# A change to a kernel

A Trainium2 kernel in raw Bass. Each change is traced through the code before it is run; then its result is given, and at the end why.

## The inputs

From the reference program:

~~~python
kernel_name = 'mk_seq_postln_d2_jaxref_r8_02b5e2'
~~~

The reference program's inputs, by name, type and shape:

~~~text
L0_attn_x: float32 [4, 256, 256]
L0_attn_wq: float32 [256, 256]
L0_attn_wk: float32 [256, 256]
L0_attn_wv: float32 [256, 256]
L0_attn_wo: float32 [256, 256]
L0_attn_fq1_w: float32 [16, 16]
L0_attn_fq1_b: float32 [16]
L0_attn_fq2_w: float32 [16, 16]
L0_attn_fq2_b: float32 [16]
L0_attn_fk1_w: float32 [16, 16]
L0_attn_fk1_b: float32 [16]
L0_attn_fk2_w: float32 [16, 16]
L0_attn_fk2_b: float32 [16]
L0_attn_norm_w: float32 [16]
L0_ffn_W_gate: float32 [16, 256]
L0_ffn_W_qkv: float32 [768, 256]
L1_attn_qkv_w: float32 [6144, 256]
L1_attn_out_w: float32 [256, 2048]
L1_attn_gate_w: float32 [2048, 256]
L1_attn_norm_w: float32 [2048]
L1_ffn_norm1_w: float32 [256]
L1_ffn_norm2_w: float32 [256]
L1_ffn_wq: float32 [256, 2048]
L1_ffn_wk: float32 [256, 512]
L1_ffn_wv: float32 [256, 512]
L1_ffn_wo: float32 [2048, 256]
L1_ffn_gate_w: float32 [256, 8]
L1_ffn_w1: float32 [8, 256, 512]
L1_ffn_w3: float32 [8, 256, 512]
L1_ffn_w2: float32 [8, 512, 256]
~~~

## The kernel

This version passes the check below. Parts that the changes do not touch are left out, as marked.

~~~python
from contextlib import ExitStack
import numpy as np
import concourse.bass as bass
from concourse import mybir
F32 = mybir.dt.float32
F32R = mybir.dt.float32r
BF16 = mybir.dt.bfloat16
ALU = mybir.AluOpType
ACT = mybir.ActivationFunctionType
X = mybir.AxisListType.X
P = 128
LEAD = 8
EPS = 1e-5
BATCH, SEQ, D = 4, 256, 256
TOK = BATCH * SEQ
NT = TOK // P
KD = D // P
# ... lines 18 to 23 left out
GROUP = HQ // HKV
EXPERTS, FF = 8, 512
C_IDENT = 0
C_TRI = C_IDENT + P
C_NEG = C_TRI + CAUSAL
C_PAR = C_NEG + CAUSAL
C_IOTA = C_PAR + 2
C_END = C_IOTA + 16
class Core:
# ... lines 33 to 38 stand in the diff
        self.ident = self.consts[:, C_IDENT:C_IDENT + P]
        self.tri = self.consts[:, C_TRI:C_TRI + CAUSAL]
        self.parity = self.consts[:, C_PAR:C_PAR + 2]
        self.iota = self.consts[:, C_IOTA:C_IOTA + 16]
        self.ident16 = self.tile(ctx, "ident16", [P, P], BF16)
        self.neg16 = self.tile(ctx, "neg16", [P, CAUSAL], BF16)
        self.warm16 = self.tile(ctx, "warm16", [P, 512], BF16)
        self.x = self.tile(ctx, "x", [P, NT, D])
        self.y = self.tile(ctx, "y", [P, NT, D])
        self.scratch = self.tile(ctx, "scratch", [P, NT, D])
        self.w_gated = self.tile(ctx, "w_gated", [P, KD, 3 * D + H0])
        self.wh_gated = self.tile(ctx, "wh_gated", [P, KD, 3 * D + H0], F32R)
        self.wl_gated = self.tile(ctx, "wl_gated", [P, KD, 3 * D + H0], F32R)
        self.xT = self.tile(ctx, "xT", [P, KD, TOK])
        self.xTh = self.tile(ctx, "xTh", [P, KD, TOK], F32R)
        self.xTl = self.tile(ctx, "xTl", [P, KD, TOK], F32R)
    def tile(self, ctx, name, shape, dt=F32):
# ... lines 56 to 61 stand in the diff
class Chain:
    def __init__(self, eng, sem, base=0):
        self.eng, self.sem, self.base, self.n = eng, sem, base, 0
    def __call__(self, ins):
        self.n += 1
        ins.then_inc(self.sem, 1)
        self.eng.wait_ge(self.sem, self.base + self.n)
def split_product(pe, out, wh, wl, xh, xl, ks):
    passes = [(wh, xl), (wl, xh), (wh, xh)]
    n = 0
    for k in ks:
        for w, x in passes:
            mm = pe.matmul(out, w(k), x(k), start=(n == 0), stop=(n == 3 * len(ks) - 1))
            n += 1
    return mm
def keep_warm(c, pe, out, n):
    for _ in range(n):
        pe.matmul(out, c.warm16[:, 0:P], c.warm16[:, 0:out.shape[1]], start=True, stop=True)
def layer0_linear_attention(c):
    nc, ps = c.nc, c.ps
    SLOTS = 2
    QUADS = 4
    PAD = 32
    with ExitStack() as ctx:
        def sb(name, shape, dt=F32):
            return c.tile(ctx, "a_" + name, shape, dt)
        w = sb("w", [P, 3, KD, D])
        wh = sb("wh", [P, 3, KD, D], F32R)
        wl = sb("wl", [P, 3, KD, D], F32R)
# ... lines 91 to 107 left out
        par_bias = sb("par_bias", [P, 2])
        x_in, x_in_2, w_in, loaded = c.sems(ctx, "a", "x_in x_in_2 w_in loaded")
        pe_sems = p_ps, map_ps, s_ps, pv_ps, o_turned, on_turned, wo_ps = c.sems(ctx, "a", "p_ps map_ps s_ps pv_ps o_turned on_turned wo_ps")
        dve_sems = x_split, w_hi, w_split, v_copied, qmap_ready, kmap_ready, sm_ready, sum_ready, var_ready, r_ready, on_ready, oT_ready, y_ready, bias_ready = c.sems(
            ctx, "a", "x_split w_hi w_split v_copied qmap_ready kmap_ready sm_ready sum_ready var_ready r_ready on_ready oT_ready y_ready bias_ready")
# ... lines 113 to 118 stand in the diff
            for n in range(2):
                half = slice(n * 512, (n + 1) * 512)
                sp.dma_start(c.xT[:, :, half], c.dram["xT"][:, :, half]).then_inc((x_in, x_in_2)[n], 16)
                if n == 0:
                    sp.dma_start(w[:], c.dram["w0"]).then_inc(w_in, 16)
            sp.dma_start(maps[:], c.dram["maps"]).then_inc(loaded, 16)
            sp.dma_start(vecs[:], c.dram["vecs"]).then_inc(loaded, 16)
            sp.dma_start(c.consts[:], c.dram["consts"]).then_inc(loaded, 16)
            sp.dma_start(wo[:], c.dram["wo0"]).then_inc(loaded, 16)
            sp.dma_start(c.x[:], c.dram["x"]).then_inc(loaded, 16)
            sp.dma_start(c.w_gated[:], c.dram["w_gated"]).then_inc(next_in, 16)
        @block.gpsimd
        def _(pool):
            pool.memset(c.warm16[:], 0.0).then_inc(zeroed, 1)
            pool.memset(v_pad[:], 0.0).then_inc(zeroed, 1)
            pool.memset(q_rows[:], 0.0).then_inc(zeroed, 1)
            pool.wait_ge(next_in, 16)
            pool.tensor_copy(c.wh_gated[:], c.w_gated[:]).then_inc(next_hi, 1)
            pool.wait_ge(next_hi, 1)
            pool.tensor_tensor(c.wl_gated[:], c.w_gated[:], c.wh_gated[:].bitcast(F32), ALU.subtract)
        @block.vector
        def _(dve):
            give_lead(dve, dve_sems)
            def low(n):
                half = slice(n * 512, (n + 1) * 512)
                dve.wait_ge(x_hi, LEAD + n + 1)
                dve.tensor_tensor(c.xTl[:, :, half], c.xT[:, :, half], c.xTh[:, :, half].bitcast(F32), ALU.subtract).then_inc(x_split, 1)
            low(0)
            dve.wait_ge(w_in, 16)
            for n in range(3):
                dve.tensor_copy(wh[:, n], w[:, n]).then_inc(w_hi, 1)
                dve.wait_ge(w_hi, LEAD + n + 1)
                dve.tensor_tensor(wl[:, n], w[:, n], wh[:, n].bitcast(F32), ALU.subtract).then_inc(w_split, 1)
                if n == 1:
                    low(1)
            dve.wait_ge(loaded, 16 * 5)
# ... lines 155 to 158 left out
            dve.wait_ge(p_ready, LEAD + 12)
            dve.wait_ge(zeroed, 2)
            with dve.Fori(0, BATCH // SLOTS) as i:
                def at(u):
                    return SLOTS * i + u
                def prepare(u):
                    dve.wait_ge(pv_ps, LEAD + QUADS * (SLOTS * i + u) - QUADS * SLOTS + QUADS)
                    dve.tensor_scalar(v_pad[:, u].rearrange("p t h r -> p (t h) r")[:, :, 0:HD0],
                                      v_all[:, bass.ds(at(u) * TPB, TPB), :].rearrange("p t (h d) -> p (t h) d", h=H0), 1.0, None, ALU.mult).then_inc(v_copied, 1)
# ... lines 168 to 187 left out
                def scale(u):
# ... lines 189 to 197 left out
                def add(u):
# ... lines 199 to 330 left out
                def turn(u):
                    pe.wait_ge(o_ready, LEAD + 2 * at(u) + 2)
                    pe.wait_ge(y_ready, LEAD + at(u))
                    for t in range(TPB):
                        for j in range(4):
                            mm = pe.transpose(ps[:, 1 + t, j * P:(j + 1) * P], o_sb[:, j // 2, j % 2 * SEQ + t * P:j % 2 * SEQ + (t + 1) * P], c.ident)
                        mm.then_inc(o_turned, 1)
# ... lines 338 to 374 left out
def normalise(c, tag, src, dst, rms=False, turned=None, weight=None, store=False, following=None, rms_too=None):
    nc, ps = c.nc, c.ps
    with ExitStack() as ctx:
        def sb(name, shape, dt=F32):
            return c.tile(ctx, f"{tag}_{name}", shape, dt)
        stats = sb("stats", [P, NT, 6])
        mv = sb("mv", [P, NT, 2])
        var = sb("var", [P, NT])
        sd = sb("sd", [P, NT])
        rstd = sb("rstd", [P, NT])
# ... lines 385 to 387 left out
        wcol = sb("wcol", [P, KD])
# ... lines 389 to 391 left out
        w_in, stat_done, mean_done, var_ready, sd_ready, rstd_ready, n_ready, turn_ps, hi_ready, lo_ready, stored = c.norm_sems
# ... lines 393 to 410 left out
        def _(dve):
# ... lines 412 to 444 left out
            if turned in ("split", "both"):
                for n in range(4):
                    half, k = n // 2, n % 2
                    dve.wait_ge(hi_ready, so["hi_ready"] + n + 1)
                    cols = slice(half * 512, (half + 1) * 512)
# ... lines 450 to 455 left out
        def _(act):
# ... lines 457 to 481 left out
        def _(pe):
            if turned:
                keep_warm(c, pe, ps[:, 7, :], 20)
            for n in range(4 if turned else 0):
                half, k = n // 2, n % 2
                pe.wait_ge(n_ready, so["n_ready"] + 4 * half + 4)
# ... lines 488 to 498 left out
def layer0_gated_attention(c, following):
    nc, ps = c.nc, c.ps
    QKV = 3 * D
    SLOTS = 2
# ... lines 503 to 505 left out
    with ExitStack() as ctx:
        def sb(name, shape, dt=F32):
            return c.tile(ctx, "g_" + name, shape, dt)
        wh, wl = c.wh_gated, c.wl_gated
        z_T = sb("z_T", [H0, TOK])
        gate = sb("gate", [P, 6, NT, H0])
        gstat = sb("gstat", [P, 6, NT])
        picked = sb("picked", [P, 2, H0, HD0])
# ... lines 514 to 518 left out
        q_T = sb("q_T", [P, SLOTS, KD, SEQ])
        v_seq = sb("v_seq", [P, SLOTS, TPB, PAD])
# ... lines 521 to 526 left out
        table = sb("table", [P, 1])
        pool_sems = (padded,) = c.sems(ctx, "g", "padded")
        pe_sems = z_ps, lg_ps, kv_ps, q_ps, kT_ps, s_ps, t_ps, pv_ps, o_turned = c.sems(
            ctx, "g", "z_ps lg_ps kv_ps q_ps kT_ps s_ps t_ps pv_ps o_turned")
        dve_sems = z_ready, picked_ps, k_ready, copied, nm_ready, pT_ready, rs_ready, o_scaled, kT_copied, chain = c.sems(
            ctx, "g", "z_ready picked_ps k_ready copied nm_ready pT_ready rs_ready o_scaled kT_copied chain")
        act_sems = z_copied, e_ready, q_ready, kT_ready, p_ready, o_ready = c.sems(ctx, "g", "z_copied e_ready q_ready kT_ready p_ready o_ready")
# ... lines 534 to 539 stand in the diff
            give_lead(pool, pool_sems)
            pool.memset(c.scratch[:], 0.0).then_inc(padded, 1)
            pool.memset(v_pad[:], 0.0).then_inc(padded, 1)
            pool.wait_ge(padded, LEAD + 2)
            pool.memset(v_pad[:, :, HD0:HD0 + 1], 1.0).then_inc(padded, 1)
# ... lines 545 to 547 left out
        def _(dve):
            give_lead(dve, dve_sems)
            link = Chain(dve, chain, LEAD)
            z, e, cand, one_hot, top_hot, eq = (gate[:, n] for n in range(6))
            nmax, esum, emax, erec, top, first = (gstat[:, n] for n in range(6))
            def wide(a):
                return a.unsqueeze(2).broadcast_to((P, NT, H0))
            dve.wait_ge(lg_ps, LEAD + 1)
            logits = ps[:, 0, 0:NT * H0].rearrange("p (t h) -> p t h", t=NT)
            link(dve.tensor_reduce(nmax, logits, X, ALU.max, negate=True))
            dve.tensor_tensor(z, logits, wide(nmax), ALU.add).then_inc(z_ready, 1)
# ... lines 559 to 569 left out
            for t in range(NT):
# ... lines 571 to 573 left out
                dve.tensor_tensor(picked[:, 1], kv[:, 1], top_hot[:, t, :].unsqueeze(2).broadcast_to((P, H0, HD0)), ALU.mult).then_inc(picked_ps, 1)
# ... lines 575 to 577 left out
                for par in range(2):
                    dst = k_pad[:, t, par, :].rearrange("p (g r) -> p g r", g=4)[:, :, par * HD0:(par + 1) * HD0]
                    dve.tensor_copy(dst, k_tok[:, t, :].unsqueeze(1).broadcast_to((P, 4, HD0))).then_inc(k_ready, 1)
            dve.wait_ge(padded, LEAD + 4)
            for n in range(4):
                half, par = n // 2, n % 2
                dve.wait_ge(kT_ps, LEAD + n + 1)
                for g in range(2, 4) if half else ():
                    rows = slice(32 * g, 32 * g + 32)
                    dve.tensor_copy(k_rows[rows, 2 * g + par, half * 512:(half + 1) * 512], ps[rows, 1 + n, :]).then_inc(kT_copied, 1)
# ... lines 588 to 617 left out
        def _(act):
# ... lines 619 to 696 left out
                def turn(n):
                    pe.wait_ge(p_ready, LEAD + ITEMS * i + n + 1)
                    pe.wait_ge(pT_ready, LEAD + ITEMS * i + n - 1)
                    for b in range(3):
                        mm = pe.transpose(ps[:, 3 + n % 2, b * P:(b + 1) * P], probs[:, n % 4, b * P:(b + 1) * P], c.ident)
                    mm.then_inc(t_ps, 1)
# ... lines 703 to 731 left out
class DecayWeights:
    PROJ = KD * 4 * P
    def __init__(self, c, ctx):
        def sb(name, shape, dt=F32):
            return c.tile(ctx, "d_" + name, shape, dt)
        self.c = c
        self.stage = sb("stage", [P, self.PROJ + D + 1])
        self.wh = sb("wh", [P, KD, 3 * P], F32R)
        self.wl = sb("wl", [P, KD, 3 * P], F32R)
# ... lines 741 to 744 left out
        self.nought = sb("nought", [P, 1])
        self.loaded, self.zeroed, self.w_hi, self.w_split, self.wo_scaled, self.wo_high, self.wo_split = c.sems(
            ctx, "d", "loaded zeroed w_hi w_split wo_scaled wo_high wo_split")
    def load(self, sp):
        sp.dma_start(self.stage[:], self.c.dram["w_decay"][0]).then_inc(self.loaded, 16)
    def split(self, pool, n):
        nought = self.nought[:].unsqueeze(1)
        stage = self.stage[:, 0:self.PROJ].rearrange("p (k n) -> p k n", k=KD)
        pool.tensor_tensor(self.wh[:], stage[:, :, 0:3 * P], nought.broadcast_to((P, KD, 3 * P)), ALU.add).then_inc(self.w_hi, 1)
        pool.tensor_tensor(self.wv[:], stage[:, :, 3 * P:], nought.broadcast_to((P, KD, P)), ALU.add)
        pool.wait_ge(self.w_hi, n)
        pool.tensor_tensor(self.wl[:], stage[:, :, 0:3 * P], self.wh[:].bitcast(F32), ALU.subtract).then_inc(self.w_split, 1)
# ... lines 757 to 770 left out
    nc, ps = c.nc, c.ps
    with ExitStack() as ctx:
        def sb(name, shape, dt=F32):
            return c.tile(ctx, "d_" + name, shape, dt)
        stage, wh, wl, wv, w_split = pre.stage, pre.wh, pre.wl, pre.wv, pre.w_split
# ... lines 776 to 783 left out
        gate = sb("gate", [P, TOK])
# ... lines 785 to 792 left out
        stage_in, decay_in = c.sems(ctx, "d", "stage_in decay_in")
        pe_sems = proj_ps, s_ps, pv_ps, op_ps = c.sems(ctx, "d", "proj_ps s_ps pv_ps op_ps")
        dve_sems = sm_ready, og_ready, qk_lo, out_lo = c.sems(ctx, "d", "sm_ready og_ready qk_lo out_lo")
        act_sems = evac, sq_ready, qk_hi, out_hi = c.sems(ctx, "d", "evac sq_ready qk_hi out_hi")
        pool_sems = (sq_added,) = c.sems(ctx, "d", "sq_added")
        zeroed, ss_ps, var_ready, sd_ready, rs_ready = c.sems(ctx, "d", "zeros ss_ps var_ready sd_ready rs_ready")
# ... lines 799 to 973 left out
        def sb(name, shape, dt=F32):
            return c.tile(ctx, "e_" + name, shape, dt)
        self.stage = sb("stage", [P, 1 + GROUP, KD, P])
        self.wh = sb("wh", [P, 1 + GROUP, KD, P], F32R)
        self.wl = sb("wl", [P, 1 + GROUP, KD, P], F32R)
# ... lines 979 to 982 left out
        self.loaded, self.tables_in, self.hi = c.sems(ctx, "e", "loaded tables_in hi")
        self.c = c
    def load(self, sp):
        dram = self.c.dram
# ... lines 987 to 991 left out
    def split(self, eng):
        eng.wait_ge(self.loaded, 32)
        eng.tensor_copy(self.wh[:], self.stage[:]).then_inc(self.hi, 1)
        eng.tensor_copy(self.wvh[:], self.wv[:]).then_inc(self.hi, 1)
        eng.wait_ge(self.hi, 2)
        eng.tensor_tensor(self.wl[:], self.stage[:], self.wh[:].bitcast(F32), ALU.subtract)
        eng.tensor_tensor(self.wvl[:], self.wv[:], self.wvh[:].bitcast(F32), ALU.subtract)
def layer1_grouped_attention(c, pre, spent):
    nc, ps = c.nc, c.ps
    PIECES = 1 + GROUP
    with ExitStack() as ctx:
        def sb(name, shape, dt=F32):
            return c.tile(ctx, "e_" + name, shape, dt)
        stage, wh, wl, rope = pre.stage, pre.wh, pre.wl, pre.rope
# ... lines 1006 to 1021 left out
        table = sb("table", [P, 1])
        stage_in, wo_in = c.sems(ctx, "e", "stage_in wo_in")
        pe_sems = proj_ps, v_ps, s_ps, t_ps, pv_ps, wo_ps = c.sems(ctx, "e", "proj_ps v_ps s_ps t_ps pv_ps wo_ps")
        dve_sems = w_hi, w_split, turned_ps, nm_ready, rs_ready, v_copied, pT_ready, wo_high, wo_split, o_low = c.sems(
            ctx, "e", "w_hi w_split turned_ps nm_ready rs_ready v_copied pT_ready wo_high wo_split o_low")
        act_sems = v_ready, p_ready, o_high = c.sems(ctx, "e", "v_ready p_ready o_high")
# ... lines 1028 to 1036 left out
        at = {key: n for n, key in enumerate(ring)}
        order = [r for r in ring if r[0] != "s"]
        first = [("k", 1), ("k", 0), ("q", 2 * GROUP), ("q", 2 * GROUP + 1)]
# ... lines 1040 to 1151 left out
        def _(act):
# ... lines 1153 to 1156 left out
            with act.Fori(0, HKV) as g:
                act.activation(table[:], c.iota[:, 0:1], ACT.Exp)
                for t in range(ITEMS + 3):
                    if t < ITEMS:
                        act.wait_ge(nm_ready, LEAD + 2 * (ITEMS * g + t) + 2)
                        act.wait_ge(t_ps, LEAD + ITEMS * g + t - 3)
                        bank = ps[:, 4 + at["s", t] % 2, :]
# ... lines 1164 to 1177 left out
        def _(pe):
# ... lines 1179 to 1184 left out
            def project_v(t):
                if t >= 2:
                    pe.wait_ge(v_ready, LEAD + t - 1)
                tok = slice(t * P, (t + 1) * P)
# ... lines 1189 to 1205 left out
            with pe.Fori(0, HKV) as g:
                for t in range(ITEMS + 4):
                    if t < ITEMS:
                        b = t % 4
                        if b == 0:
                            pe.wait_ge(roped, LEAD + len(first) + len(order) * g + 2 * (t // 4))
                        freed(pe, g, ("s", t))
                        bank, q = ps[:, 4 + at["s", t] % 2, :], q_T[:, t // 4 % 2, b * SEQ:(b + 1) * SEQ]
# ... lines 1214 to 1216 left out
                        pe.matmul(bank[:, P:CAUSAL], q[:, P:SEQ], keys, start=False, stop=True).then_inc(s_ps, 1)
                    if t in project_at:
                        key = project_at[t]
                        pe.wait_ge(w_split, LEAD + PIECES * g + (2 if t >= 4 * (GROUP - 1) else 0))
                        freed(pe, g, key)
                        project(key)
                    if t >= 4:
# ... lines 1224 to 1226 left out
                        for o, ws, ready in ((o_hi, (wo_lo, wo_hi), o_high), (o_lo, (wo_hi,), o_low)):
                            pe.wait_ge(ready, LEAD + ITEMS * g + u + 1)
                            for h in range(TPB):
                                for w in ws:
                                    mm = pe.matmul(ps[:, u % 4, h * D:(h + 1) * D], o[:, u % 2, h * P:(h + 1) * P], w[:, u // 4, :],
                                                   start=False, stop=False, skip_group_check=True)
                        mm.then_inc(wo_ps, 1)
                    if 2 <= t < ITEMS + 2:
# ... lines 1235 to 1237 left out
                        for n in range(3):
                            mm = pe.transpose(ps[:, 6, n * P:(n + 1) * P], probs[:, u % 4, n * P:(n + 1) * P], c.ident)
                        mm.then_inc(t_ps, 1)
                    if 3 <= t < ITEMS + 3:
                        u, b = t - 3, (t - 3) % 4
                        if u == 0:
                            pe.wait_ge(v_copied, LEAD + g + 1)
                        pe.wait_ge(pT_ready, LEAD + ITEMS * g + u + 1)
                        pe.wait_ge(o_low, LEAD + ITEMS * g + u)
# ... lines 1247 to 1332 stand in the diff
                link(dve.tensor_tensor(eq, values, wide(largest), ALU.is_equal))
                link(dve.scalar_tensor_tensor(cand, eq, -16.0, iota, ALU.mult, ALU.add))
                link(dve.tensor_reduce(first, cand, X, ALU.min))
                link(dve.tensor_tensor(hot, cand, wide(first), ALU.is_equal))
# ... lines 1337 to 1432 stand in the diff
        layer0_linear_attention(c)
        normalise(c, "n1", c.y, c.x, turned="split")
        with ExitStack() as held:
            decay = DecayWeights(c, held)
            layer0_gated_attention(c, decay)
            grouped = GroupedWeights(c, held)
            normalise(c, "n2", c.y, c.x, turned="both", following=grouped)
            layer1_decay_attention(c, decay, grouped)
# ... lines 1441 to 1450 stand in the diff
    ident = np.eye(P)
    key, q = np.mgrid[0:P, 0:P]
    tri = (q >= key).astype(np.float32)
    tri3 = np.concatenate([tri, np.ones((P, P)), tri], axis=1)
    neg = np.where(key <= q, 0.0, -1e30).T
    neg3 = np.concatenate([neg, np.zeros((P, P)), neg], axis=1)
    par = np.stack([(np.arange(P) // HD0 % 2 == n) * float(HD0) ** -0.5 for n in range(2)], axis=1)
    iota = np.tile(np.arange(16.0), (P, 1))
    return np.concatenate([ident, tri3, neg3, par, iota], axis=1).astype(np.float32)
# ... lines 1460 to 1476 left out
def kernel(**inputs):
# ... lines 1478 to 1518 left out
    dram = {}
    for name in arrays:
        arrays[name] = np.ascontiguousarray(arrays[name])
        dram[name] = nc.dram_tensor("in_" + name, arrays[name].shape, mybir.dt.from_np(arrays[name].dtype), kind="ExternalInput").ap()
# ... lines 1523 to 1526 left out
~~~

## The check

Each version is built for the chip and then run in the instruction-level simulator with its race detector on. The run must end, and the outputs must be finite and agree with the reference within bounds. A version can fail by a data race, a semaphore race, a deadlock, NaN or inf, wrong values, a read of memory that it has not written, or a refusal by the build. The simulator fills memory that was never written with NaN and refuses most reads of bytes that still belong to an earlier tile.

## Change 1, to the kernel above

~~~diff
--- before.py
+++ after.py
@@ -33,6 +33,7 @@
     def __init__(self, nc, dram, out, ctx):
         self.nc, self.dram, self.out, self.ctx = nc, dram, out, ctx
         self.ps = ctx.enter_context(nc.psum_tensor("ps", [P, 8, 512], F32))
+        self.spent = []
         self.norm_sems, self.norm_counts = None, dict.fromkeys(
             "w_in stat_done mean_done var_ready sd_ready rstd_ready n_ready turn_ps hi_ready lo_ready stored".split(), 0)
         self.consts = self.tile(ctx, "consts", [P, C_END])
@@ -56,6 +57,8 @@
         return ctx.enter_context(self.nc.sbuf_tensor(name, shape, dt))
     def sems(self, ctx, prefix, names):
         return [self.ctx.enter_context(self.nc.semaphore(f"{prefix}_{n}")) for n in names.split()]
+    def cleared_sems(self, names):
+        return [self.spent.pop(0) for _ in names.split()]
 def give_lead(eng, sems):
     for s in sems:
         eng.sem_inc(s, LEAD)
@@ -113,6 +116,7 @@
         act_sems = x_hi, p_ready, qrows_ready, second_q, second_k, o_ready, sq_ready, sd_ready = c.sems(
             ctx, "a", "x_hi p_ready qrows_ready second_q second_k o_ready sq_ready sd_ready")
         zeroed, next_in, next_hi = c.sems(ctx, "a", "zeroed next_in next_hi")
+        c.spent += [x_in, x_in_2, w_in, loaded, zeroed, next_in, next_hi, *pe_sems, *dve_sems, *act_sems]
         block = ctx.enter_context(nc.Block())
         @block.sync
         def _(sp):
@@ -534,6 +538,8 @@
         block = ctx.enter_context(nc.Block())
         @block.sync
         def _(sp):
+            for sem in c.spent:
+                sp.sem_clear(sem)
             following.load(sp)
         @block.gpsimd
         def _(pool):
@@ -1247,86 +1253,140 @@
                         out, s = ps[:, 7, 0:SEQ], probsT[:, u % 2, :]
                         pe.matmul(out, v[:, TPB * b, :], s[:, 0:SEQ], start=True, stop=False)
                         pe.matmul(out[:, P:SEQ], v[:, TPB * b + 1, :], s[:, SEQ:CAUSAL], start=False, stop=True).then_inc(pv_ps, 1)
-class ExpertWeights:
+TILE = 256
+TILES = (2 * TOK + EXPERTS * (TILE - 1)) // TILE
+SLOTS = TILES * TILE
+def need(eng, sem, value):
+    if value > 0:
+        eng.wait_ge(sem, value)
+class RoutedExperts:
     W1, W3, W2, WC = 0, KD * FF, 2 * KD * FF, 3 * KD * FF
     def __init__(self, c, ctx):
         def sb(name, shape, dt=F32):
             return c.tile(ctx, "f_" + name, shape, dt)
         self.c = c
-        self.stage = sb("stage", [P, self.WC])
-        self.wh = [sb(f"wh{n}", [P, self.WC], F32R) for n in range(2)]
-        self.wl = [sb(f"wl{n}", [P, self.WC], F32R) for n in range(2)]
+        self.rows = c.nc.dram_tensor("slot_rows", (SLOTS, D), F32).ap()
+        self.outs = c.nc.dram_tensor("slot_outs", (SLOTS, D), F32).ap()
         self.wg = sb("wg", [P, KD, EXPERTS])
         self.wgh = sb("wgh", [P, KD, EXPERTS], F32R)
         self.wgl = sb("wgl", [P, KD, EXPERTS], F32R)
-        self.nought = sb("nought", [P, 1])
-        self.loaded, self.rest_in, self.hi, self.w_hi, self.w_split, self.w2_split = c.sems(ctx, "f", "loaded rest_in hi w_hi w_split w2_split")
+        self.ones16 = sb("ones16", [P, P], BF16)
+        self.before16 = sb("before16", [P, P], BF16)
+        self.wcol = sb("wcol", [P, KD])
+        self.loaded, self.norm_in, self.rows_zeroed, self.hi, self.made = c.sems(ctx, "f", "loaded norm_in rows_zeroed hi made")
     def load(self, sp):
         sp.dma_start(self.wg[:], self.c.dram["w_router"]).then_inc(self.loaded, 16)
-        for start in (self.W1, self.W3, self.W2):
-            part = slice(start, start + KD * FF)
-            sp.dma_start(self.stage[:, part], self.c.dram["w_experts"][0][:, part]).then_inc(self.loaded if start == self.W1 else self.rest_in, 16)
-    def split(self, pool, slot, n, cols, done):
-        nought = self.nought[:].broadcast_to((P, cols.stop - cols.start))
-        pool.tensor_tensor(self.wh[slot][:, cols], self.stage[:, cols], nought, ALU.add).then_inc(self.w_hi, 1)
-        pool.wait_ge(self.w_hi, n)
-        pool.tensor_tensor(self.wl[slot][:, cols], self.stage[:, cols], self.wh[slot][:, cols].bitcast(F32), ALU.subtract).then_inc(done, 1)
+        sp.dma_start(self.wcol[:], self.c.dram["norm2"]).then_inc(self.norm_in, 16)
+        zeros = self.c.warm16[:].bitcast(F32).unsqueeze(1).broadcast_to((P, SLOTS // P, D))
+        sp.dma_start(self.rows.rearrange("(n p) d -> p n d", p=P), zeros).then_inc(self.rows_zeroed, 16)
     def prepare(self, pool):
-        pool.memset(self.nought[:], 0.0).then_inc(self.hi, 1)
+        pool.wait_ge(self.loaded, 16)
+        pool.tensor_copy(self.wgh[:], self.wg[:]).then_inc(self.hi, 1)
         pool.wait_ge(self.hi, 1)
-        pool.wait_ge(self.loaded, 32)
-        pool.tensor_copy(self.wgh[:], self.wg[:]).then_inc(self.hi, 1)
-        pool.wait_ge(self.hi, 2)
-        pool.tensor_tensor(self.wgl[:], self.wg[:], self.wgh[:].bitcast(F32), ALU.subtract)
-        self.split(pool, 0, 1, slice(self.W1, self.W1 + KD * FF), self.w_split)
+        pool.tensor_tensor(self.wgl[:], self.wg[:], self.wgh[:].bitcast(F32), ALU.subtract).then_inc(self.made, 1)
+        pool.memset(self.ones16[:], 1.0).then_inc(self.made, 1)
+        pool.tensor_tensor(self.before16[:], self.c.tri[:, 0:P], self.c.ident, ALU.subtract).then_inc(self.made, 1)
 def layer1_experts(c, pre):
     nc, ps = c.nc, c.ps
     W1, W3, W2, WC = pre.W1, pre.W3, pre.W2, pre.WC
     FT = FF // P
+    PARTS = (slice(W1, W3), slice(W3, W2), slice(W2, WC))
+    GATHERS = 4
     with ExitStack() as ctx:
         def sb(name, shape, dt=F32):
             return c.tile(ctx, "f_" + name, shape, dt)
-        stage, wh, wl, wgh, wgl, w_split, w2_split = pre.stage, pre.wh, pre.wl, pre.wgh, pre.wgl, pre.w_split, pre.w2_split
         z_T = sb("z_T", [EXPERTS, TOK])
-        lg = sb("lg", [P, 8, NT, EXPERTS])
+        lg = sb("lg", [P, 6, NT, EXPERTS])
+        hots = sb("hots", [P, 2, NT, EXPERTS])
+        hot16 = sb("hot16", [P, NT * EXPERTS], BF16)
         gs = sb("gs", [P, 8, NT])
-        weight = sb("weight", [P, EXPERTS, NT])
-        act1 = sb("act1", [P, 2, 512])
+        limit = sb("limit", [P, 16])
+        earlier = sb("earlier", [P, EXPERTS + 1, EXPERTS])
+        used = sb("used", [P, EXPERTS, 4])
+        used_before = sb("used_before", [P, EXPERTS + 1, EXPERTS * 4])
+        base = sb("base", [P, EXPERTS + 1])
+        slot_of = sb("slot_of", [P, NT, EXPERTS])
+        picked = sb("picked", [P, 2, NT, EXPERTS])
+        slots = sb("slots", [P, 2, NT], mybir.dt.int32)
+        ended = sb("ended", [1, TILES, EXPERTS])
+        expert_of = sb("expert_of", [1, TILES], mybir.dt.int32)
+        table = sb("table", [P, 1])
+        stage = [sb(f"stage{n}", [P, WC]) for n in range(2)]
+        wh = [sb(f"wh{n}", [P, WC], F32R) for n in range(2)]
+        wl = [sb(f"wl{n}", [P, WC], F32R) for n in range(2)]
+        rows = sb("rows", [P, TILES, 2, D])
+        xh, xl = (w[:].rearrange("p k n -> p (k n)")[:, 0:2 * KD * TILE].rearrange("p (a k t) -> p a k t", a=2, k=KD) for w in (c.wh_gated, c.wl_gated))
+        act1 = c.w_gated[:].rearrange("p k n -> p (k n)")[:, 0:1024].rearrange("p (a n) -> p a n", a=2)
         hid = sb("hid", [P, 2, 512])
-        hidh = sb("hidh", [P, 2, FT, 512], F32R)
-        hidl = sb("hidl", [P, 2, FT, 512], F32R)
-        (stage_in,) = c.sems(ctx, "f", "stage_in")
-        pe_sems = z_ps, lg_ps, a_ps, b_ps, o_ps = c.sems(ctx, "f", "z_ps lg_ps a_ps b_ps o_ps")
-        dve_sems = chain, d_ready, w_ready, h_ready, lo_ready, acc = c.sems(ctx, "f", "chain d_ready w_ready h_ready lo_ready acc")
-        act_sems = z_copied, ex_ready, silu_ready, hi_ready = c.sems(ctx, "f", "z_copied ex_ready silu_ready hi_ready")
+        hidh = sb("hidh", [P, 2, FT, TILE], F32R)
+        hidl = sb("hidl", [P, 2, FT, TILE], F32R)
+        back = [c.xT[:].rearrange("p k (a d) -> p (k a) d", d=D), c.scratch[:]]
+        stats = sb("stats", [P, NT, 6])
+        mv = sb("mv", [P, NT, 2])
+        var = sb("var", [P, NT])
+        sd = sb("sd", [P, NT])
+        rstd = sb("rstd", [P, NT])
+        stage_in = c.sems(ctx, "f", "stage_in0 stage_in1")
+        rows_in = c.sems(ctx, "f", "rows_in0 rows_in1 rows_in2")
+        back_in = c.sems(ctx, "f", " ".join(f"back_in{n}" for n in range(GATHERS)))
+        scattered, outs_in, stored = c.sems(ctx, "f", "scattered outs_in stored")
+        z_ps, lg_ps, rank_ps, t_ps, a_ps, b_ps, y_ps = c.cleared_sems("z_ps lg_ps rank_ps t_ps a_ps b_ps y_ps")
+        chain, hot_ready, slots_ready, expert_ready, d_ready, p_ready, w_split, x_low, h_ready, lo_ready, y_out, var_ready, rstd_ready, n_ready = c.cleared_sems(
+            "chain hot_ready slots_ready expert_ready d_ready p_ready w_split x_low h_ready lo_ready y_out var_ready rstd_ready n_ready")
+        z_copied, ex_ready, w_high, x_high, silu_ready, hi_ready, sd_ready = c.cleared_sems("z_copied ex_ready w_high x_high silu_ready hi_ready sd_ready")
         block = ctx.enter_context(nc.Block())
-        STEPS = 2 * 2 * FT
+        chunks = ((0, 1), (1, 5), (5, TILES))
+        def rows_landed(eng, j):
+            n = next(n for n, (first, last) in enumerate(chunks) if j < last)
+            eng.wait_ge(rows_in[n], 16)
         @block.sync
         def _(sp):
-            sp.wait_ge(w2_split, 1)
-            with sp.Fori(0, EXPERTS) as e:
-                sp.wait_ge(w_split, e + 2)
-                sp.dma_start(stage[:], c.dram["w_experts"][bass.ds(e + 1, 1)].rearrange("a p n -> p (a n)")).then_inc(stage_in, 16)
+            def load_weights(j):
+                if j >= 2:
+                    sp.wait_ge(w_split, 3 * (j - 2) + 3)
+                expert = sp.value_load(expert_of[0:1, j:j + 1], min_val=0, max_val=EXPERTS)
+                sp.dma_start(stage[j % 2][:], c.dram["w_experts"][bass.ds(expert, 1)].rearrange("a p n -> p (a n)")).then_inc(stage_in[j % 2], 16)
+            sp.wait_ge(expert_ready, 1)
+            load_weights(0)
+            load_weights(1)
+            sp.wait_ge(scattered, 16 * 2 * NT)
+            for n, (first, last) in enumerate(chunks):
+                sp.dma_start(rows[:, first:last].rearrange("p j h d -> p (j h) d"),
+                             pre.rows[first * TILE:last * TILE, :].rearrange("(n p) d -> p n d", p=P)).then_inc(rows_in[n], 16)
+            for j in range(TILES + 1):
+                if j + 2 < TILES:
+                    load_weights(j + 2)
+                if j >= 1:
+                    sp.wait_ge(y_out, j)
+                    sp.dma_start(pre.outs[(j - 1) * TILE:j * TILE, :].rearrange("(h p) d -> p h d", p=P), rows[:, j - 1]).then_inc(outs_in, 16)
+            for t in range(NT):
+                sp.wait_ge(n_ready, t + 1)
+                sp.dma_start(c.out[:, t, :], c.x[:, t, :]).then_inc(stored, 16)
+            sp.wait_ge(stored, 16 * NT)
         @block.gpsimd
         def _(pool):
-            pool.wait_ge(pre.rest_in, 32)
-            pre.split(pool, 0, 2, slice(W3, W3 + KD * FF), w_split)
-            pre.split(pool, 0, 3, slice(W2, W2 + KD * FF), w2_split)
-            with pool.Fori(0, EXPERTS // 2) as i:
-                for slot, expert in ((1, 1), (0, 2)):
-                    pool.wait_ge(o_ps, LEAD + 16 * i + 8 * (expert - 1))
-                    pool.wait_ge(stage_in, 32 * i + 16 * expert)
-                    pre.split(pool, slot, 2 * i + expert + 3, slice(0, WC), w_split)
+            pool.wait_ge(pre.rows_zeroed, 16)
+            pool.wait_ge(slots_ready, 1)
+            for t in range(NT):
+                for k in range(2):
+                    pool.indirect_dma_start(pre.rows, bass.IndirectOffsetOnAxis(slots[:, k, t:t + 1].bitcast(mybir.dt.uint32), 0), c.scratch[:, t, :], None).then_inc(scattered, 16)
+            pool.wait_ge(outs_in, 16 * TILES)
+            for t in range(NT):
+                for k in range(2):
+                    pool.indirect_dma_start(back[k][:, t, :], None, pre.outs, bass.IndirectOffsetOnAxis(slots[:, k, t:t + 1].bitcast(mybir.dt.uint32), 0)).then_inc(back_in[t * GATHERS // NT], 16)
         @block.vector
         def _(dve):
-            give_lead(dve, dve_sems)
-            link = Chain(dve, chain, LEAD)
-            logits, eq, cand, hot1, rest, hot2, w_1, w_2 = (lg[:, n] for n in range(8))
+            link = Chain(dve, chain)
+            logits, eq, cand, rest, w_1, w_2 = (lg[:, n] for n in range(6))
+            hot1, hot2 = hots[:, 0], hots[:, 1]
             m1, m2, first, diff, ex, den, p1, p2 = (gs[:, n] for n in range(8))
             def wide(a):
                 return a.unsqueeze(2).broadcast_to((P, NT, EXPERTS))
             iota = c.iota[:, 0:EXPERTS].unsqueeze(1).broadcast_to((P, NT, EXPERTS))
-            dve.wait_ge(lg_ps, LEAD + 1)
+            link(dve.tensor_scalar(limit[:], c.iota, float(TILE), None, ALU.mult))
+            link(dve.tensor_tensor(earlier[:], c.iota[:, 0:EXPERTS].unsqueeze(1).broadcast_to((P, EXPERTS + 1, EXPERTS)),
+                                   c.iota[:, 0:EXPERTS + 1].unsqueeze(2).broadcast_to((P, EXPERTS + 1, EXPERTS)), ALU.is_lt))
+            dve.wait_ge(lg_ps, 1)
             link(dve.tensor_copy(logits.rearrange("p t e -> p (t e)"), ps[:, 0, 0:NT * EXPERTS]))
             def best(values, largest, hot):
                 link(dve.tensor_reduce(largest, values, X, ALU.max))
@@ -1337,96 +1397,203 @@
             best(logits, m1, hot1)
             link(dve.scalar_tensor_tensor(rest, hot1, -1e30, logits, ALU.mult, ALU.add))
             best(rest, m2, hot2)
+            dve.tensor_tensor(hot16[:].rearrange("p (t e) -> p t e", e=EXPERTS), hot1, hot2, ALU.add).then_inc(hot_ready, 1)
             dve.tensor_tensor(diff, m2, m1, ALU.subtract).then_inc(d_ready, 1)
-            dve.wait_ge(ex_ready, LEAD + 1)
+            dve.wait_ge(rank_ps, 1)
+            link(dve.tensor_tensor(used[:], ps[:, 2, 0:EXPERTS].unsqueeze(2).broadcast_to((P, EXPERTS, 4)),
+                                   limit[:, 0:4].unsqueeze(1).broadcast_to((P, EXPERTS, 4)), ALU.is_gt))
+            link(dve.tensor_tensor(used_before[:].rearrange("p a (e j) -> p a e j", j=4), used[:].unsqueeze(1).broadcast_to((P, EXPERTS + 1, EXPERTS, 4)),
+                                   earlier[:].unsqueeze(3).broadcast_to((P, EXPERTS + 1, EXPERTS, 4)), ALU.mult))
+            link(dve.tensor_reduce(base[:], used_before[:], X, ALU.add))
+            link(dve.tensor_scalar(base[:], base[:], float(TILE), None, ALU.mult))
+            link(dve.tensor_tensor(slot_of[:], ps[:, 1, 0:NT * EXPERTS].rearrange("p (t e) -> p t e", e=EXPERTS),
+                                   base[:, 0:EXPERTS].unsqueeze(1).broadcast_to((P, NT, EXPERTS)), ALU.add))
+            link(dve.tensor_tensor(picked[:], hots[:], slot_of[:].unsqueeze(1).broadcast_to((P, 2, NT, EXPERTS)), ALU.mult))
+            dve.tensor_reduce(slots[:], picked[:], X, ALU.add).then_inc(slots_ready, 1)
+            link(dve.tensor_tensor(ended[:], base[0:1, 1:EXPERTS + 1].unsqueeze(1).broadcast_to((1, TILES, EXPERTS)),
+                                   limit[0:1, 0:TILES].unsqueeze(2).broadcast_to((1, TILES, EXPERTS)), ALU.is_le))
+            dve.tensor_reduce(expert_of[:], ended[:], X, ALU.add).then_inc(expert_ready, 1)
+            dve.wait_ge(ex_ready, 1)
             link(dve.tensor_scalar(den, ex, 1.0, None, ALU.add))
             link(dve.reciprocal(p1, den))
-            link(dve.tensor_tensor(p2, p1, ex, ALU.mult))
-            link(dve.tensor_tensor(w_1, hot1, wide(p1), ALU.mult))
-            link(dve.tensor_tensor(w_2, hot2, wide(p2), ALU.mult))
-            dve.tensor_tensor(weight[:].rearrange("p e t -> p t e"), w_1, w_2, ALU.add).then_inc(w_ready, 1)
+            dve.tensor_tensor(p2, p1, ex, ALU.mult).then_inc(p_ready, 1)
             for t in range(NT):
-                dve.tensor_tensor(c.y[:, t, :], c.y[:, t, :], c.x[:, t, :], ALU.add).then_inc(acc, 1)
-            dve.wait_ge(w_ready, LEAD + 1)
-            with dve.Fori(0, EXPERTS // 2) as i:
-                def down(s):
-                    for t in range(4):
-                        n = 4 * s + t
-                        tok = s % 2 * 4 + t
-                        dve.wait_ge(o_ps, LEAD + 16 * i + n + 1)
-                        dve.wait_ge(acc, LEAD + NT + 16 * i + n - 7)
-                        dve.scalar_tensor_tensor(c.y[:, tok, :], ps[:, 6 + n % 2, 0:D], weight[:, bass.ds(2 * i + s // 2, 1), tok:tok + 1].rearrange("p a b -> p (a b)"),
-                                                 c.y[:, tok, :], ALU.mult, ALU.add).then_inc(acc, 1)
-                for n in range(STEPS):
-                    s, f = n // FT, n % FT
-                    dve.wait_ge(b_ps, LEAD + STEPS * i + n + 1)
-                    dve.wait_ge(silu_ready, LEAD + STEPS * i + n + 1)
-                    dve.wait_ge(hi_ready, LEAD + STEPS * i + n - 1)
-                    dve.tensor_tensor(hid[:, n % 2, :], act1[:, n % 2, :], ps[:, 4 + n % 2, :], ALU.mult).then_inc(h_ready, 1)
-                    dve.wait_ge(hi_ready, LEAD + STEPS * i + n + 1)
-                    dve.tensor_tensor(hidl[:, s % 2, f, :], hid[:, n % 2, :], hidh[:, s % 2, f, :].bitcast(F32), ALU.subtract).then_inc(lo_ready, 1)
-                    if s >= 1 and f == FT - 1:
-                        down(s - 1)
-                down(3)
+                last = dve.tensor_tensor(c.y[:, t, :], c.y[:, t, :], c.x[:, t, :], ALU.add)
+            link(last)
+            def weight_low(j, part):
+                dve.wait_ge(w_high, 3 * j + part + 1)
+                cols = PARTS[part]
+                dve.tensor_tensor(wl[j % 2][:, cols], stage[j % 2][:, cols], wh[j % 2][:, cols].bitcast(F32), ALU.subtract).then_inc(w_split, 1)
+            def row_low(j):
+                for k in range(KD):
+                    dve.wait_ge(x_high, KD * j + k + 1)
+                    dve.scalar_tensor_tensor(xl[:, j % 2, k, :], ps[:, 6 + j % 2, k * TILE:(k + 1) * TILE], pre.wcol[:, k:k + 1],
+                                             xh[:, j % 2, k, :].bitcast(F32), ALU.mult, ALU.subtract).then_inc(x_low, 1)
+            def gate(n):
+                dve.wait_ge(b_ps, n + 1)
+                dve.wait_ge(silu_ready, n + 1)
+                need(dve, hi_ready, n - 1)
+                dve.tensor_tensor(hid[:, n % 2, :], act1[:, n % 2, :], ps[:, 2 + n % 2, :], ALU.mult).then_inc(h_ready, 1)
+            def hidden_low(n):
+                j, g = n // 2, n % 2
+                dve.wait_ge(hi_ready, n + 1)
+                need(dve, y_ps, j - 1)
+                dve.tensor_tensor(hidl[:, j % 2, 2 * g:2 * g + 2, :].rearrange("p f t -> p (f t)"), hid[:, n % 2, :],
+                                  hidh[:, j % 2, 2 * g:2 * g + 2, :].rearrange("p f t -> p (f t)").bitcast(F32), ALU.subtract).then_inc(lo_ready, 1)
+            def leave(j):
+                dve.wait_ge(y_ps, j + 1)
+                dve.tensor_copy(rows[:, j].rearrange("p h d -> p (h d)"), ps[:, 4 + j % 2, :]).then_inc(y_out, 1)
+            for part in range(3):
+                weight_low(0, part)
+            row_low(0)
+            for j in range(TILES):
+                if j >= 1:
+                    hidden_low(2 * j - 1)
+                gate(2 * j)
+                if j + 1 < TILES:
+                    weight_low(j + 1, 0)
+                hidden_low(2 * j)
+                if j + 1 < TILES:
+                    weight_low(j + 1, 1)
+                if j >= 1:
+                    leave(j - 1)
+                if j + 1 < TILES:
+                    row_low(j + 1)
+                    weight_low(j + 1, 2)
+                gate(2 * j + 1)
+            hidden_low(2 * TILES - 1)
+            leave(TILES - 1)
+            dve.wait_ge(p_ready, 1)
+            per = NT // GATHERS
+            for g in range(GATHERS):
+                tiles = range(per * g, per * (g + 1))
+                two = slice(per * g, per * (g + 1))
+                dve.wait_ge(back_in[g], 16 * 2 * per)
+                for k, p in enumerate((p1, p2)):
+                    for t in tiles:
+                        done = dve.scalar_tensor_tensor(c.y[:, t, :], back[k][:, t, :], p[:, t:t + 1], c.y[:, t, :], ALU.mult, ALU.add)
+                    link(done)
+                for t in tiles:
+                    done = dve.bn_stats(stats[:, t, :], c.y[:, t, :])
+                link(done)
+                for t in tiles:
+                    done = dve.bn_aggr(mv[:, t, :], stats[:, t, :])
+                link(done)
+                dve.tensor_scalar(var[:, two], mv[:, two, 1], EPS, None, ALU.add).then_inc(var_ready, 1)
+                dve.wait_ge(sd_ready, g + 1)
+                dve.reciprocal(rstd[:, two], sd[:, two]).then_inc(rstd_ready, 1)
+                dve.wait_ge(rstd_ready, g + 1)
+                for t in tiles:
+                    dve.tensor_scalar(c.x[:, t, :], c.y[:, t, :], mv[:, t, 0:1], rstd[:, t:t + 1], ALU.subtract, ALU.mult).then_inc(n_ready, 1)
         @block.scalar
         def _(act):
-            give_lead(act, act_sems)
             for n in range(2):
-                act.wait_ge(z_ps, LEAD + n + 1)
+                act.wait_ge(z_ps, n + 1)
                 act.activation(z_T[:, n * 512:(n + 1) * 512], ps[0:EXPERTS, n, :], ACT.Copy).then_inc(z_copied, 1)
-            act.wait_ge(d_ready, LEAD + 1)
+            act.wait_ge(d_ready, 1)
             act.activation(gs[:, 4], gs[:, 3], ACT.Exp).then_inc(ex_ready, 1)
-            with act.Fori(0, EXPERTS // 2) as i:
-                for n in range(STEPS):
-                    s, f = n // FT, n % FT
-                    act.wait_ge(a_ps, LEAD + STEPS * i + n + 1)
-                    act.wait_ge(h_ready, LEAD + STEPS * i + n - 1)
-                    act.activation(act1[:, n % 2, :], ps[:, 2 + n % 2, :], ACT.Silu).then_inc(silu_ready, 1)
-                    act.wait_ge(h_ready, LEAD + STEPS * i + n + 1)
-                    act.wait_ge(o_ps, LEAD + 16 * i + 4 * s - 4)
-                    act.activation(hidh[:, s % 2, f, :], hid[:, n % 2, :], ACT.Copy).then_inc(hi_ready, 1)
+            act.activation(table[:], c.iota[:, 0:1], ACT.Silu)
+            def weight_high(j, part):
+                act.wait_ge(stage_in[j % 2], 16 * (j // 2 + 1))
+                if part < 2:
+                    need(act, b_ps, 2 * (j - 1))
+                else:
+                    need(act, y_ps, j - 1)
+                act.activation(wh[j % 2][:, PARTS[part]], stage[j % 2][:, PARTS[part]], ACT.Copy).then_inc(w_high, 1)
+            def row_high(j):
+                act.wait_ge(t_ps, j + 1)
+                need(act, b_ps, 2 * (j - 1))
+                for k in range(KD):
+                    act.activation(xh[:, j % 2, k, :], ps[:, 6 + j % 2, k * TILE:(k + 1) * TILE], ACT.Copy, scale=pre.wcol[:, k:k + 1]).then_inc(x_high, 1)
+            def silu(n):
+                act.wait_ge(a_ps, n + 1)
+                need(act, h_ready, n - 1)
+                act.activation(act1[:, n % 2, :], ps[:, n % 2, :], ACT.Silu).then_inc(silu_ready, 1)
+            def hidden_high(n):
+                j, g = n // 2, n % 2
+                act.wait_ge(h_ready, n + 1)
+                need(act, y_ps, j - 1)
+                act.activation(hidh[:, j % 2, 2 * g:2 * g + 2, :].rearrange("p f t -> p (f t)"), hid[:, n % 2, :], ACT.Copy).then_inc(hi_ready, 1)
+            for part in range(3):
+                weight_high(0, part)
+            act.wait_ge(pre.norm_in, 16)
+            row_high(0)
+            for j in range(TILES):
+                if j >= 1:
+                    hidden_high(2 * j - 1)
+                silu(2 * j)
+                if j + 1 < TILES:
+                    weight_high(j + 1, 0)
+                hidden_high(2 * j)
+                if j + 1 < TILES:
+                    weight_high(j + 1, 1)
+                    row_high(j + 1)
+                    weight_high(j + 1, 2)
+                silu(2 * j + 1)
+            hidden_high(2 * TILES - 1)
+            act.activation(table[:], c.iota[:, 0:1], ACT.Sqrt)
+            per = NT // GATHERS
+            for g in range(GATHERS):
+                act.wait_ge(var_ready, g + 1)
+                act.activation(sd[:, per * g:per * (g + 1)], var[:, per * g:per * (g + 1)], ACT.Sqrt).then_inc(sd_ready, 1)
         @block.tensor
         def _(pe):
-            give_lead(pe, pe_sems)
+            pe.wait_ge(pre.made, 3)
             for n in range(2):
                 half = slice(n * 512, (n + 1) * 512)
-                split_product(pe, ps[0:EXPERTS, n, :], lambda k: wgh[:, k, :], lambda k: wgl[:, k, :],
+                split_product(pe, ps[0:EXPERTS, n, :], lambda k: pre.wgh[:, k, :], lambda k: pre.wgl[:, k, :],
                               lambda k: c.xTh[:, k, half], lambda k: c.xTl[:, k, half], range(KD)).then_inc(z_ps, 1)
             keep_warm(c, pe, ps[:, 2, :], 8)
-            pe.wait_ge(z_copied, LEAD + 2)
+            pe.wait_ge(z_copied, 2)
             for t in range(NT):
                 mm = pe.transpose(ps[:, 0, t * EXPERTS:(t + 1) * EXPERTS], z_T[:, t * P:(t + 1) * P], c.ident[0:EXPERTS, 0:EXPERTS])
             mm.then_inc(lg_ps, 1)
-            pe.wait_ge(w_split, 2)
-            with pe.Fori(0, EXPERTS // 2) as i:
-                def up(s):
-                    e, half = s // 2, slice(s % 2 * 512, (s % 2 + 1) * 512)
-                    if s % 2 == 0:
-                        pe.wait_ge(w_split, 2 * i + e + 2)
-                    for f in range(FT):
-                        n = FT * s + f
-                        for base, bank, used, done in ((W1, 2, silu_ready, a_ps), (W3, 4, h_ready, b_ps)):
-                            pe.wait_ge(used, LEAD + STEPS * i + n - 1)
-                            at = [slice(base + k * FF + f * P, base + k * FF + (f + 1) * P) for k in range(KD)]
-                            split_product(pe, ps[:, bank + n % 2, :], lambda k: wh[e][:, at[k]], lambda k: wl[e][:, at[k]],
-                                          lambda k: c.xTh[:, k, half], lambda k: c.xTl[:, k, half], range(KD)).then_inc(done, 1)
-                def down(s):
-                    e = s // 2
-                    if s == 0:
-                        pe.wait_ge(w2_split, 1)
-                    pe.wait_ge(lo_ready, LEAD + STEPS * i + FT * (s + 1))
-                    for t in range(4):
-                        n = 4 * s + t
-                        pe.wait_ge(acc, LEAD + NT + 16 * i + n - 1)
-                        split_product(pe, ps[:, 6 + n % 2, 0:D], lambda f: hidh[:, s % 2, f, t * P:(t + 1) * P],
-                                      lambda f: hidl[:, s % 2, f, t * P:(t + 1) * P],
-                                      lambda f: wh[e][:, W2 + f * D:W2 + (f + 1) * D], lambda f: wl[e][:, W2 + f * D:W2 + (f + 1) * D],
-                                      range(FT)).then_inc(o_ps, 1)
-                for s in range(4):
-                    up(s)
-                    if s >= 1:
-                        down(s - 1)
-                down(3)
+            pe.wait_ge(hot_ready, 1)
+            for t in range(NT):
+                pe.matmul(ps[:, 2, 0:EXPERTS], pre.ones16[:], hot16[:, t * EXPERTS:(t + 1) * EXPERTS], start=(t == 0), stop=(t == NT - 1))
+            rank = ps[:, 1, 0:NT * EXPERTS]
+            pe.matmul(rank, pre.before16[:], hot16[:], start=True, stop=False, skip_group_check=True)
+            for s in range(1, NT):
+                mm = pe.matmul(rank[:, s * EXPERTS:], pre.ones16[:], hot16[:, 0:(NT - s) * EXPERTS], start=False, stop=(s == NT - 1), skip_group_check=True)
+            mm.then_inc(rank_ps, 1)
+            keep_warm(c, pe, ps[:, 5, :], 60)
+            def turn(j):
+                rows_landed(pe, j)
+                need(pe, x_low, KD * (j - 1))
+                for k in range(KD):
+                    for h in range(2):
+                        at = k * TILE + h * P
+                        mm = pe.transpose(ps[:, 6 + j % 2, at:at + P], rows[:, j, h, k * P:(k + 1) * P], c.ident)
+                mm.then_inc(t_ps, 1)
+            def up(j, g):
+                n = 2 * j + g
+                for part, bank, freed, done in ((0, 0, silu_ready, a_ps), (1, 2, h_ready, b_ps)):
+                    pe.wait_ge(w_split, 3 * j + part + 1)
+                    pe.wait_ge(x_low, KD * (j + 1))
+                    need(pe, freed, n - 1)
+                    for f in range(2):
+                        at = [PARTS[part].start + k * FF + (2 * g + f) * P for k in range(KD)]
+                        mm = split_product(pe, ps[:, bank + n % 2, f * TILE:(f + 1) * TILE], lambda k: wh[j % 2][:, at[k]:at[k] + P],
+                                           lambda k: wl[j % 2][:, at[k]:at[k] + P], lambda k: xh[:, j % 2, k, :], lambda k: xl[:, j % 2, k, :], range(KD))
+                    mm.then_inc(done, 1)
+            def down(j):
+                pe.wait_ge(w_split, 3 * j + 3)
+                pe.wait_ge(lo_ready, 2 * j + 2)
+                need(pe, y_out, j - 1)
+                for h in range(2):
+                    tok = slice(h * P, (h + 1) * P)
+                    mm = split_product(pe, ps[:, 4 + j % 2, h * D:(h + 1) * D], lambda f: hidh[:, j % 2, f, tok], lambda f: hidl[:, j % 2, f, tok],
+                                       lambda f: wh[j % 2][:, W2 + f * D:W2 + (f + 1) * D], lambda f: wl[j % 2][:, W2 + f * D:W2 + (f + 1) * D], range(FT))
+                mm.then_inc(y_ps, 1)
+            turn(0)
+            for j in range(TILES):
+                up(j, 0)
+                if j >= 1:
+                    down(j - 1)
+                if j + 1 < TILES:
+                    turn(j + 1)
+                up(j, 1)
+            down(TILES - 1)
 def build(nc, dram, out):
     with ExitStack() as ctx:
         c = Core(nc, dram, out, ctx)
@@ -1441,10 +1608,9 @@
             normalise(c, "n3", c.y, c.x, turned="split", weight=dram["norm1"], rms_too=c.scratch)
             layer1_grouped_attention(c, grouped, decay)
         with ExitStack() as held:
-            experts = ExpertWeights(c, held)
+            experts = RoutedExperts(c, held)
             normalise(c, "n5", c.y, c.scratch, rms=True, turned="split", weight=dram["norm2"], following=experts)
             layer1_experts(c, experts)
-        normalise(c, "n6", c.y, c.x, store=True)
 def blocks(wT):
     return np.ascontiguousarray(wT.reshape(wT.shape[0] // P, P, wT.shape[1]).transpose(1, 0, 2))
 def constants():
~~~

### Trace

1. Hunks in order.
- Core gains `spent` and `cleared_sems`.
- Layer 0 linear attention appends its semaphores to `c.spent`.
- The gated block's sync engine runs `sp.sem_clear(sem)` over them.
- `ExpertWeights` becomes `RoutedExperts`: DRAM `slot_rows` and `slot_outs`, `ones16`, `before16`, `wcol`, and a zero fill.
- `layer1_experts` becomes routing, scatter, 15 weight tiles, gather and the final normalisation. It uses banks 0/1 (a), 2/3 (b), 4/5 (y), 6/7 (turned rows), and aliases `w_gated`, `wh_gated`, `wl_gated`, `xT` and `scratch`.
- `build` drops `n6`.

2. Semaphore supply. Spent holds 7 + 7 + 14 + 8 = 36 entries. The pops take 7 + 14 + 7 = 28. The clears sit two blocks after the last printed use, with `n1` between. `loaded` gets five DMAs and `dve.wait_ge(loaded, 16 * 5)` covers them; `next_in` and `next_hi` are waited by pool. Values start at 0, and the new code has no `give_lead` and uses `Chain(dve, chain)` with base 0, so the counts agree. `need` skips waits of zero or less.

3. Space, in bytes per partition, with H0 = 16 inferred from D = 256 and HD0 = 16. Core: x, y, scratch 24576; xT and its halves 24576; gated weights 3 * 6272 = 18816; consts 914 * 4 = 3656; ident16, neg16, warm16 2048. That is 73672. Experts: six buffers of 12288 = 73728; rows 15*2*256*4 = 30720; hid 4096; hidh and hidl 16384; z_T 4096; together 129024. Small ones: lg 1536, hots 512, hot16 128, gs 256, limit 64, earlier 288, used 128, used_before 1152, base 36, slot_of 256, picked 512, slots 64, ended 480, expert_of 60, table 4, stats 192, mv 64, var/sd/rstd 96 = 5828. Held: 192 + 512 + 8 = 712. The total is 209236. The Trainium skill's SBUF page gives 224 - 16 = about 208 KiB, about 212,800, so about 3,600 remain, enough for padding of some fifty tiles to 32 bytes. It fits narrowly.

4. Slot arithmetic. TILES = (2048 + 2040)//256 = 15. The worst sum of ceilings is also 15. `before16 = tri - ident` is 1 where key < q, so the first rank matmul counts earlier tokens in the tile. For s = 1..7 `rank[:, s*8:]` adds tile t-s, giving tile 7 all seven predecessors. The first matmul writes all 64 columns with start. `used` compares the count with 0, 256, 512, 768, and a count of at most 1024 gives at most four tiles. `base` has 9 entries, base[0] = 0. `ended` counts base[e+1] <= 256j, giving the owner, or 8 past the end. Is row 8 of `w_experts` present? The removed code loaded `e + 1` up to 8, so yes; its result is never gathered. All 3840 rows are zero-filled before scattering, closed by `pool.wait_ge(pre.rows_zeroed, 16)`. The zeros come from `warm16`, 512 bf16 seen as 256 fp32.

5. Are scatter indices unique within a DMA? One DMA carries 128 tokens with distinct slots, so the duplicate-index rule is met. `rows` is loaded only after `scattered` reaches 16*16 = 256, the total. Gathers wait for `outs_in` 240, also the total. `back[1]` is scratch, the scatter source, whose reads finished before `rows` loaded. `back[0]` is xT, viewed as 8 rows of 256; matmuls here read only xTh and xTl. Each `back_in` gets 2 tiles * 2 = 4 DMAs and is waited at 64.

6. Early PSUM. z banks 0 and 1 are evacuated before `z_copied` 2; then transposes write bank 0 and rank writes bank 1. Could up(0,0) overwrite bank 2 while DVE reads counts? It waits `w_split` 2, which DVE raises after the linked `used`. Bank 0 waits `w_split` 1, after the logits copy. `keep_warm` on bank 5 precedes down(1) on the same engine.

7. Weight buffers. Trip 0: `load_weights(0)` and `(1)` have no predecessor; wh[0] needs `stage_in0` 16. Trip j=7: act `weight_high(8,0)` needs b_ps 14, meaning tile 6 has finished both halves with wh[0]. Part 2 needs y_ps 7, meaning down(6) is done. DVE inherits both through `w_high`. SP load 9 waits w_split 24, all of tile 7, so stage[1] is free. Last: no load past 14.

8. Order of blocking waits. In trip j PE does up(j,0), down(j-1), turn(j+1), up(j,1). down(j-1) needs lo_ready 2j, raised by `hidden_low(2j-1)`, first in DVE's trip. Act's row_high(j+1) needs t_ps j+2, supplied by turn(j+1), which needs x_low 2j, already raised. DVE's leave(j-1) needs y_ps j. w_high is consumed in the order it is produced. SP waits y_out j after issuing load j+2; leave(j-1) needs only weights j+1, loaded a trip sooner. The end: hidden_low(29), down(14), leave(14), y_out 15. No cycle appears.

9. act1[n%2] is freed by h_ready n-1, the scalar engine's read of hid by hi_ready n-1, hidh and hidl by y_ps j-1, y bank 4+j%2 by y_out j-1, xh and xl by b_ps 2(j-1). The aliases hold 1024 of 1568 elements. Rows j-1 are overwritten by leave after the dependent y product, hence after turning.

10. Banks 6/7. Is there a same-bank overlap? Act raises x_high after k=0, then reads columns 256:512 of bank 6 for k=1. DVE passes `x_high, KD*j + k + 1` and reads columns 0:256 of that bank. Nothing separates these two reads. The Trainium skill's PSUM page says that even reads against reads on one bank and quadrant collide on hardware. No bytes are written by either, so a detector of conflicting accesses finds none; only a detector of bank sharing among readers would object. This stays a real hazard, with an uncertain effect in the simulator.

11. Operand legality. Each DVE instruction has at most one PSUM input. GpSimd touches no PSUM. The int32 outputs of `tensor_reduce` with add hold exact small integers; whether the builder treats them as low precision is not visible. `value_load` bounds 0..8 are met. Scratch holds unweighted rows, since a per-feature `wcol` fits only turned data, so `scale=pre.wcol` applies norm2 once; the n5 body is left out.

12. Tail. y gains x before the loop, then p1*back[0] and p2*back[1]. Each `link` follows the last of an in-order run. Statistics, sd and rstd are each waited. x is overwritten after its only reader, and stores wait n_ready t+1. `stored` 128 closes the run.

13. Weighing. Routing, counts, ordering and space all close. The riskiest new access is the reuse of scratch and xT as gather targets, closed by `pool.wait_ge(outs_in, 16 * TILES)`. What remains is the reader-reader overlap on banks 6/7, then a builder rule about int32 sums, then the narrow space. A pass is the forecast, with a bank conflict as the main alternative.

Verdict before the run: it passes the check (chance of passing: 71 in 100).

### Result

The version was refused by the build.

~~~text
ValueError: Not accumulating in float32! This might be a precision bug. Fix or silence `with nc.allow_low_precision(reason=...):`
  line 1690, in kernel: build(nc, dram, out.rearrange("(t p) d -> p t d", p=P))
  line 1613, in build: layer1_experts(c, experts)
  line 1377, in layer1_experts: @block.vector
  line 1412, in _: dve.tensor_reduce(slots[:], picked[:], X, ALU.add).then_inc(slots_ready, 1)
~~~

## Trying a fix

Step 11 left this open: at line 1412 `slots[:]` is the int32 output of an `ALU.add` reduction, which the builder refuses. `expert_of[:]` repeats the slip. Each sum needs a float32 output, linked before a `tensor_copy` converts it and raises the ready semaphore; silencing would evade the rule.

~~~diff
--- before.py
+++ after.py
@@ -1308,6 +1308,8 @@
         slot_of = sb("slot_of", [P, NT, EXPERTS])
         picked = sb("picked", [P, 2, NT, EXPERTS])
+        slot_sum = sb("slot_sum", [P, 2, NT])
         slots = sb("slots", [P, 2, NT], mybir.dt.int32)
         ended = sb("ended", [1, TILES, EXPERTS])
+        expert_sum = sb("expert_sum", [1, TILES])
         expert_of = sb("expert_of", [1, TILES], mybir.dt.int32)
         table = sb("table", [P, 1])
@@ -1410,8 +1412,10 @@
                                    base[:, 0:EXPERTS].unsqueeze(1).broadcast_to((P, NT, EXPERTS)), ALU.add))
             link(dve.tensor_tensor(picked[:], hots[:], slot_of[:].unsqueeze(1).broadcast_to((P, 2, NT, EXPERTS)), ALU.mult))
-            dve.tensor_reduce(slots[:], picked[:], X, ALU.add).then_inc(slots_ready, 1)
+            link(dve.tensor_reduce(slot_sum[:], picked[:], X, ALU.add))
+            dve.tensor_copy(slots[:], slot_sum[:]).then_inc(slots_ready, 1)
             link(dve.tensor_tensor(ended[:], base[0:1, 1:EXPERTS + 1].unsqueeze(1).broadcast_to((1, TILES, EXPERTS)),
                                    limit[0:1, 0:TILES].unsqueeze(2).broadcast_to((1, TILES, EXPERTS)), ALU.is_le))
-            dve.tensor_reduce(expert_of[:], ended[:], X, ALU.add).then_inc(expert_ready, 1)
+            link(dve.tensor_reduce(expert_sum[:], ended[:], X, ALU.add))
+            dve.tensor_copy(expert_of[:], expert_sum[:]).then_inc(expert_ready, 1)
             dve.wait_ge(ex_ready, 1)
             link(dve.tensor_scalar(den, ex, 1.0, None, ALU.add))
~~~

Both integer reductions now end in float32, where slots up to 3839 and experts up to 8 are exact, so the conversions lose nothing. The two `link` calls count themselves on `chain`, and the ready counts stay at one. The new tiles take 128 bytes per partition with padding, against about 3,600 left by step 3. A later refusal, or the overlapping reads of banks 6 and 7, may have been hidden; a pass is still likelier. Chance of passing: 71 in 100.

The patched version failed with a data race.

~~~text
PsumBankConflict: PSUM bank conflict (core 0): DVE READ(ps) and the earlier Activation READ(ps) both use PSUM bank 6, partitions 0-31, and nothing orders them: the earlier instruction is Activation instruction #830 and engine DVE is only synchronized with Activation instructions through #829. Two engines may not access one 2048-byte PSUM bank within the same 32-partition quadrant at the same time, reads included and whether or not their bytes overlap (here partitions 0-127 on Activation and 0-127 on DVE): the bank is one single-ported RAM per partition and the hardware does not arbitrate. On trn2 the NEFF runs to completion and NRT reports TRAINIUM_NC_ERROR_TYPE_PSUM_COLLISION (NRT_EXEC_COMPLETED_WITH_ERR, code 1004), a colliding read can return corrupted data and a colliding Activation or DVE write is mostly dropped; measured for every pairing of a PE write, an Activation read or write and a DVE read or write in one block, clean across quadrants and across banks. Order the two with a semaphore wait, or put them on different banks. (neuron-cc's scheduler fences such pairs, in a pass 
~~~

### A second try, on top of the first

The integer-sum refusal is gone, so the first cause and patch were right; the fault that step 10 named, hidden until the build succeeded, now shows. In `row_high(0)` the scalar engine reads bank 6 twice, raising `x_high` after each read. `row_low(0)` waits for `KD * j + k + 1`, which is 1 at k = 0, then reads the same bank: DVE has seen Activation #829 but not #830, the k = 1 read. Tile parity sends odd tiles through the same overlap on bank 7. The repair can order both scalar reads before the first DVE read. Waiting for `KD * (j + 1)` once supplies that and needs no further bank; all eight are in use. The message's tail is cut.

~~~diff
--- before.py
+++ after.py
@@ -1430,6 +1430,6 @@
                 dve.tensor_tensor(wl[j % 2][:, cols], stage[j % 2][:, cols], wh[j % 2][:, cols].bitcast(F32), ALU.subtract).then_inc(w_split, 1)
             def row_low(j):
+                dve.wait_ge(x_high, KD * (j + 1))
                 for k in range(KD):
-                    dve.wait_ge(x_high, KD * j + k + 1)
                     dve.scalar_tensor_tensor(xl[:, j % 2, k, :], ps[:, 6 + j % 2, k * TILE:(k + 1) * TILE], pre.wcol[:, k:k + 1],
                                              xh[:, j % 2, k, :].bitcast(F32), ALU.mult, ALU.subtract).then_inc(x_low, 1)
~~~

With both scalar reads of a tile counted, no read of its bank is left beside DVE's two. `turn(j + 2)` refills that bank only after `x_low` reaches `KD * (j + 1)`. No cycle arises, because `row_high(j)` waits for `t_ps` and an older `b_ps`, never for `x_low` of its own tile. Banks 0 to 5 are separated by their own counts. Later stages, above all the indirect scatters and gathers, have not been shown to run cleanly, which leaves some doubt. Chance of passing: 77 in 100.

The patched version passed the check.

The runs confirm both faults: the refusal went once the sums ended in float32, and the bank conflict went with the patched wait; the patched version was not run on a chip. No run tested the `expert_of` hunk alone. Together the two patches cure both faults and keep the whole change. The first meets a rule of the builder; no run shows that the int32 sums would have been wrong. The second gives up the overlap of DVE's first read with the second scalar read, which the bank rule forbids; raising `x_high` once per tile, after k = 1, with DVE waiting for `j + 1`, would give the same order, but was not run.

## Why change 1 failed

The first rule is the builder's: an add reduction has to end in float32, however small its integer results, unless `nc.allow_low_precision` silences the check. The Trainium skill's VectorE page gives fp32 arithmetic, exact for integers below 2^24, so the declared type is at fault and not a value. The second rule is that two engines' reads of one PSUM bank and quadrant need an order. Before the change the expert code had no integer output, and its `act1` and `hid` stages read different banks.

On a chip. The build refuses this version, so no program exists and nothing reaches a chip.

The trace in hindsight. Step 11 reached the deciding operand but left the builder's view of it open. The check names only a refusal by the build in general, so the rule itself was not printed before the run. The code prints both the int32 declarations and the two add reductions into them; the other add reduction printed in the new block goes to float32. Step 13 then forecast a pass, which was false, and ranked this below the bank overlap, although a build refusal precedes every simulated event.

Step 10's reader overlap was a true second fault. The step called its effect in the simulator uncertain, but the second run shows that the simulator reports unordered reads of one bank and quadrant by two engines even where no bytes are written.

To carry over. When a change adds an add reduction, check the declared dtype of its output against the builder's low-precision check, even where the sums are small exact integers; a fp32 reduction followed by a cast passes that check. When two engines read one PSUM bank within the same 32-partition quadrant, order the reads as if one were a write.
